# A change to a kernel

A Trainium2 kernel in Tile for eight cores. Each change is traced through the code before it is run; then its result is given, and at the end why.

## The inputs

From the reference program:

~~~python
kernel_name = 'mk_xattn_seq_d1_seqx_r2_8ccbed'
~~~

The reference program's inputs, by name, type and shape, before any split over the cores:

~~~text
x: bfloat16 [32, 512, 512]
ctx_1024: bfloat16 [32, 512, 512]
L0_xattn_q_norm_g: bfloat16 [512]
L0_xattn_q_norm_b: bfloat16 [512]
L0_xattn_kv_norm_g: bfloat16 [512]
L0_xattn_kv_norm_b: bfloat16 [512]
L0_xattn_Wq: bfloat16 [512, 512]
L0_xattn_Wk: bfloat16 [512, 512]
L0_xattn_Wv: bfloat16 [512, 512]
L0_xattn_Wo: bfloat16 [512, 512]
L0_xattn_bo: bfloat16 [512]
~~~

## The kernel

This version passes the check below.

~~~python
from contextlib import ExitStack
import concourse.bass as bass
import concourse.tile as tile
from concourse import mybir
from concourse.libnrt import (
    PhysicalAddress,
    get_dma_mask_from_physical,
    logical_to_physical_core_id,
)
from concourse.masks import make_identity
AF = mybir.ActivationFunctionType
ALU = mybir.AluOpType
ET = mybir.EngineType
BF = mybir.dt.bfloat16
F32 = mybir.dt.float32
NB = 4
EPS = 1e-5
SCALE = 1.0 / (32.0**0.5)
P = "L0_xattn_"
def input_shard_spec():
    return {
        "x": (("core_a", "core_b", "hbm"), None, None),
        "ctx_1024": (("core_a", "core_b", "hbm"), None, None),
    }
class Jobs:
    def __init__(self):
        self.items = []
    def add(self, release, due, cost, fn):
        self.items.append([release, due, len(self.items), cost, fn])
    def take(self, now, budget):
        while True:
            ready = [i for i in self.items if i[0] <= now]
            if not ready:
                return max(budget, 0.0) if budget > 0 else budget
            best = min(ready, key=lambda i: (i[1], i[2]))
            if budget <= 0 and best[1] > now:
                return budget
            self.items.remove(best)
            best[4]()
            budget -= best[3]
def kernel(tc, ins, outs):
    nc = tc.nc
    x, ctx, out = ins["x"], ins["ctx_1024"], outs[0]
    flat = lambda t: t.flatten().rearrange("(p f) -> p f", p=128)
    recv_d = nc.dram_tensor("recv_d", [3, 7, 128, 2048], BF)
    with (
        tc.sbuf_pool(name="const", bufs=1) as cp,
        tc.sbuf_pool(name="work", bufs=1) as wp,
        tc.psum_pool(name="psum", bufs=1) as pp,
        tc.manual_schedule(engines={ET.PE, ET.Activation, ET.DVE, ET.Pool, ET.SP}),
        ExitStack() as stack,
    ):
        xs = [cp.tile([128, 4, 512], BF, name=f"x{b}") for b in range(NB)]
        cs = [cp.tile([128, 4, 512], BF, name=f"c{b}") for b in range(NB)]
        W = {n: cp.tile([128, 4, 512], BF, name=n) for n in ("Wq", "Wk", "Wv", "Wo")}
        gb_raw = cp.tile([128, 4, 4], BF, name="gb_raw")
        gb = cp.tile([128, 4, 4], F32, name="gb")
        bo = cp.tile([128, 512], BF, name="bo")
        one0 = cp.tile([128, 128], BF, name="one0")
        ident = cp.tile([128, 128], BF, name="ident")
        neghalf = cp.tile([128, 4], F32, name="neghalf")
        recv = cp.tile([128, 7, 2048], BF, name="recv")
        rs = cp.tile([128, NB, 64], F32, name="rs")
        def load_tok(dst, src):
            nc.sync.dma_start(
                out=dst[:].rearrange("p n d -> p (n d)"), in_=flat(src)
            )
        def load_w(n):
            nc.sync.dma_start(
                out=W[n][:], in_=ins[P + n][:, :].rearrange("(d p) h -> p d h", p=128)
            )
        load_tok(cs[0], ctx[0])
        load_tok(xs[0], x[0])
        load_w("Wk")
        for k, n in enumerate(("q_norm_g", "q_norm_b", "kv_norm_g", "kv_norm_b")):
            nc.gpsimd.dma_start(
                out=gb_raw[:, k, :].unsqueeze(2),
                in_=ins[P + n][:].rearrange("(d p) -> p d", p=128).unsqueeze(2),
            )
        load_w("Wq")
        load_w("Wv")
        load_w("Wo")
        nc.vector.memset(bo[:], 0.0)
        nc.vector.memset(one0[:], 0.0)
        nc.vector.memset(one0[0:1, :], 1.0)
        nc.vector.memset(neghalf[:], -0.5)
        nc.sync.dma_start(out=bo[0:1, :], in_=ins[P + "bo"][:].unsqueeze(0))
        for b in range(1, NB):
            load_tok(cs[b], ctx[b])
            load_tok(xs[b], x[b])
        make_identity(nc, ident[:])
        tc_cc = stack.enter_context(
            tc.collective(
                replica_groups=[list(range(8))], shared_outs=[recv_d[:], recv[:]], sems=NB
            )
        )
        def misc(shape, dt=F32):
            return pp.tile(shape, dt, name="misc", tag="misc", bufs=4)
        QT, KT, VA, XT, CT, CTX, CTT, Y = {}, {}, {}, {}, {}, {}, {}, {}
        mv, rstd, nmr, xn = {}, {}, {}, {}
        def ln_stats(b, which, n):
            src = (xs if which == "x" else cs)[b]
            key = (b, which)
            if n == 0:
                mv[key] = wp.tile([128, 4, 2], F32, name="mv", tag="mv", bufs=4)
            st = wp.tile([128, 6], F32, name="st", tag="st", bufs=4)
            nc.vector.bn_stats(st[:], src[:, n, :])
            nc.vector.bn_aggr(mv[key][:, n, :], st[:])
        def ln_rstd(b, which):
            key = (b, which)
            ve = wp.tile([128, 4], F32, name="ve", tag="ve", bufs=4)
            rstd[key] = wp.tile([128, 4], F32, name="rstd", tag="rstd", bufs=4)
            nmr[key] = wp.tile([128, 4], F32, name="nmr", tag="nmr", bufs=4)
            nc.gpsimd.tensor_scalar(
                ve[:], mv[key][:, :, 1], EPS, 0.0, op0=ALU.add, op1=ALU.add
            )
            nc.gpsimd.tensor_tensor(rstd[key][:], ve[:], neghalf[:], op=ALU.pow)
            nc.gpsimd.tensor_scalar(
                ve[:], mv[key][:, :, 0], -1.0, 0.0, op0=ALU.mult, op1=ALU.add
            )
            nc.gpsimd.tensor_tensor(nmr[key][:], ve[:], rstd[key][:], op=ALU.mult)
            xn[key] = wp.tile([128, 4, 512], BF, name="xn", tag="xn" + which, bufs=1)
        def ln_norm(b, which, n, eng):
            key = (b, which)
            src = (xs if which == "x" else cs)[b]
            eng.tensor_scalar(
                xn[key][:, n, :],
                src[:, n, :],
                rstd[key][:, n : n + 1],
                nmr[key][:, n : n + 1],
                op0=ALU.mult,
                op1=ALU.add,
            )
        def job_xt(b, which, d2, act=False):
            T = XT if which == "x" else CT
            if d2 == 0:
                T[b] = wp.tile([128, 4, 512], BF, name="T" + which, tag="T" + which, bufs=1)
            ps = misc([128, 2, 512], BF)
            for j in range(2):
                d = d2 * 2 + j
                for n in range(4):
                    nc.tensor.transpose(
                        ps[:, j, n * 128 : n * 128 + 128],
                        xn[(b, which)][:, n, d * 128 : d * 128 + 128],
                        ident[:],
                    )
            k = 0 if which == "x" else 2
            for j in range(2):
                d = d2 * 2 + j
                g1, b1 = gb[:, k, d : d + 1], gb[:, k + 1, d : d + 1]
                if act and j == 1:
                    nc.scalar.activation(T[b][:, d, :], ps[:, j, :], AF.Identity, bias=b1, scale=g1)
                else:
                    nc.vector.tensor_scalar(T[b][:, d, :], ps[:, j, :], g1, b1, op0=ALU.mult, op1=ALU.add)
        def evac(dst, src, act=False):
            if act:
                nc.scalar.copy(dst, src)
            else:
                nc.vector.tensor_copy(dst, src)
        def job_qk(b, which, m, act=False):
            T, w, D = (XT, "Wq", QT) if which == "q" else (CT, "Wk", KT)
            D[(b, m)] = wp.tile([128, 512], BF, name=which + "T", tag=which + "T", bufs=6)
            ps = misc([128, 512])
            for d in range(4):
                nc.tensor.matmul(
                    ps[:], W[w][:, d, m * 128 : m * 128 + 128], T[b][:, d, :],
                    start=(d == 0), stop=(d == 3),
                )
            evac(D[(b, m)][:], ps[:], act)
        def job_v(b, c, act=False):
            if c == 0:
                VA[b] = wp.tile([128, 4, 16, 33], BF, name="VA", tag="VA", bufs=2)
                nc.gpsimd.memset(VA[b][:, :, :, 32:33], 1.0)
            ps = misc([128, 512])
            for d in range(4):
                nc.tensor.matmul(
                    ps[:], CT[b][:, d, c * 128 : c * 128 + 128], W["Wv"][:, d, :],
                    start=(d == 0), stop=(d == 3),
                )
            evac(VA[b][:, c, :, 0:32], ps[:].rearrange("p (h e) -> p h e", h=16), act)
        avps = {}
        def job_av(b, m, n2, half):
            if half == 0:
                avps[(b, m, n2)] = misc([128, 2, 4, 33])
            ps = avps[(b, m, n2)]
            n = n2 * 2 + half
            for hl in range(4):
                for c in range(4):
                    nc.tensor.matmul(
                        ps[:, half, hl, :],
                        PT[(b, m)][:, c, hl, n * 128 : n * 128 + 128],
                        VA[b][:, c, m * 4 + hl, :],
                        start=(c == 0), stop=(c == 3),
                    )
            if half == 1:
                if m == 0 and n2 == 0:
                    CTX[b] = wp.tile([128, 4, 512], BF, name="ctxo", tag="ctxo", bufs=1)
                r = rs[:, b, m * 16 + n2 * 8 : m * 16 + n2 * 8 + 8]
                nc.vector.reciprocal(r.rearrange("p (n h) -> p n h", n=2), ps[:, :, :, 32])
                nc.vector.tensor_tensor(
                    CTX[b][:, n2 * 2 : n2 * 2 + 2, m * 128 : m * 128 + 128].rearrange(
                        "p n (h e) -> p n h e", h=4
                    ),
                    ps[:, :, :, 0:32],
                    r.rearrange("p (n h) -> p n h", n=2).unsqueeze(3).to_broadcast([128, 2, 4, 32]),
                    op=ALU.mult,
                )
        def job_ct(b, m):
            if m == 0:
                CTT[b] = wp.tile([128, 4, 512], BF, name="ctt", tag="ctt", bufs=3)
            ps = misc([128, 512], BF)
            for n in range(4):
                nc.tensor.transpose(
                    ps[:, n * 128 : n * 128 + 128],
                    CTX[b][:, n, m * 128 : m * 128 + 128],
                    ident[:],
                )
            evac(CTT[b][:, m, :], ps[:])
        def job_wo(b, n):
            if n == 0:
                Y[b] = wp.tile([128, 4, 512], BF, name="y", tag="y", bufs=2)
            ps = misc([128, 512])
            for m in range(4):
                nc.tensor.matmul(
                    ps[:], CTT[b][:, m, n * 128 : n * 128 + 128], W["Wo"][:, m, :],
                    start=(m == 0), stop=False,
                )
            nc.tensor.matmul(ps[:], one0[:], bo[:], start=False, stop=True)
            ge = wp.tile([128, 512], F32, name="ge", tag="ge", bufs=3)
            nc.scalar.activation(ge[:], ps[:], AF.Gelu)
            nc.gpsimd.tensor_tensor(Y[b][:, n, :], ge[:], xs[b][:, n, :], op=ALU.add)
        cc = tc_cc
        def send(b):
            dst_t = recv if b == NB - 1 else recv_d
            for arm in tc.SwitchCoreId([ET.Pool, ET.SP], n=256):
                rank = arm.logical % 8
                if rank == 0:
                    total = 0
                    for r in range(1, 8):
                        ph = logical_to_physical_core_id(arm.logical + r, arm.node_id_4)
                        m = get_dma_mask_from_physical(ph, int(arm) % 128)
                        total += bin(m).count("1")
                    if b == 0:
                        cc.wait_entry_barrier(synchronizes=[recv_d[:], recv[:]])
                    nc.sync.dma_start(
                        out=flat(out[b]), in_=Y[b][:].rearrange("p n d -> p (n d)")
                    )
                    cc.wait_inc(cc.sems[b], total, acquire=[dst_t[:]])
                    for r in range(1, 8):
                        src = dst_t[:, r - 1, :] if b == NB - 1 else dst_t[b, r - 1]
                        nc.sync.dma_start(out=flat(out[4 * r + b]), in_=src)
                else:
                    me = int(arm) % 128
                    tgt = logical_to_physical_core_id(
                        arm.logical - arm.logical % 8, arm.node_id_4
                    )
                    pa = PhysicalAddress.from_phys(tgt, node_id=arm.node_id_4)
                    dst = dst_t[:, rank - 1, :] if b == NB - 1 else dst_t[b, rank - 1]
                    cc.remote_dma(
                        dst,
                        Y[b][:].rearrange("p n d -> p (n d)"),
                        remote_sem=cc.sems[b],
                        pid=pa.pnc,
                        routing_id=pa.rid,
                        dma_engine_mask=get_dma_mask_from_physical(me, tgt),
                    )
        for n in range(4):
            ln_stats(0, "c", n)
        ln_rstd(0, "c")
        for n in range(4):
            ln_stats(0, "x", n)
        nc.vector.tensor_copy(gb[:], gb_raw[:])
        for n in range(4):
            ln_norm(0, "c", n, nc.vector if n % 2 == 0 else nc.gpsimd)
        ln_rstd(0, "x")
        for n in range(4):
            ln_norm(0, "x", n, nc.vector if n % 2 == 0 else nc.gpsimd)
        for d2 in range(2):
            job_xt(0, "c", d2, act=True)
        job_qk(0, "k", 0, act=True)
        for d2 in range(2):
            job_xt(0, "x", d2, act=True)
        job_qk(0, "q", 0, act=True)
        jobs = Jobs()
        STEPS = 32 * NB
        PT = {}
        sps = {}
        def scores(t):
            b, s = divmod(t, 32)
            m, r = divmod(s, 8)
            c, pr = divmod(r, 2)
            ps = pp.tile([128, 2, 512], F32, name="S", tag="S", bufs=2)
            for j in range(2):
                hl = pr * 2 + j
                nc.tensor.matmul(
                    ps[:, j, :],
                    KT[(b, m)][hl * 32 : hl * 32 + 32, c * 128 : c * 128 + 128],
                    QT[(b, m)][hl * 32 : hl * 32 + 32, :],
                    start=True, stop=True,
                )
            sps[t] = ps
        def expo(t):
            b, s = divmod(t, 32)
            m, r = divmod(s, 8)
            c, pr = divmod(r, 2)
            if r == 0:
                PT[(b, m)] = wp.tile([128, 4, 4, 512], BF, name="PT", tag="PT", bufs=2)
            nc.scalar.activation(
                PT[(b, m)][:, c, pr * 2 : pr * 2 + 2, :], sps[t][:], AF.Exp, scale=SCALE
            )
        for b in range(NB):
            t0 = 32 * b
            if b > 0:
                for d2 in range(2):
                    jobs.add(t0 - 21, t0 - 14, 0.45, lambda b=b, d2=d2: job_xt(b, "c", d2))
                for d2 in range(2):
                    jobs.add(t0 - 17, t0 - 10, 0.45, lambda b=b, d2=d2: job_xt(b, "x", d2))
            for m in range(4):
                if b > 0 or m > 0:
                    jobs.add(t0 - 12, t0 + 8 * m - 4, 0.87, lambda b=b, m=m: job_qk(b, "k", m))
                    jobs.add(t0 - 12, t0 + 8 * m - 3, 0.87, lambda b=b, m=m: job_qk(b, "q", m))
            for c in range(4):
                jobs.add(t0 - 8, t0 + 3 + c, 0.87, lambda b=b, c=c: job_v(b, c))
            for m in range(4):
                e = t0 + 8 * m + 9
                for n2 in range(2):
                    for half in range(2):
                        k = n2 * 2 + half
                        jobs.add(e, e + 1 + k, 0.45, lambda b=b, m=m, n2=n2, half=half: job_av(b, m, n2, half))
                jobs.add(e + 5, e + 6, 0.22, lambda b=b, m=m: job_ct(b, m))
        gelu_at = {0: 76, 1: 76, 2: 108, 3: 999}
        budget = 0.0
        scores(0)
        for t in range(STEPS):
            b, s = divmod(t, 32)
            expo(t)
            if t + 1 < STEPS:
                scores(t + 1)
            if b + 1 < NB:
                if s < 4:
                    ln_stats(b + 1, "c", s)
                elif s < 8:
                    ln_stats(b + 1, "x", s - 4)
                if s == 4:
                    ln_rstd(b + 1, "c")
                if s == 8:
                    ln_rstd(b + 1, "x")
                if 5 <= s < 9:
                    ln_norm(b + 1, "c", s - 5, nc.gpsimd)
                if 9 <= s < 13:
                    ln_norm(b + 1, "x", s - 9, nc.gpsimd)
            budget = jobs.take(t, budget + 0.72)
            for bb in range(NB):
                if gelu_at[bb] == t:
                    for n in range(4):
                        job_wo(bb, n)
                    send(bb)
        jobs.take(10**6, 10**6)
        for n in range(4):
            job_wo(NB - 1, n)
        send(NB - 1)
~~~

## The check

Each version is built for the chip and then run in the instruction-level simulator with its race detector on. The run must end, and the outputs must be finite and agree with the reference within bounds. A version can fail by a data race, a semaphore race, a deadlock, NaN or inf, wrong values, a read of memory that it has not written, or a refusal by the build. The simulator fills memory that was never written with NaN and refuses most reads of bytes that still belong to an earlier tile. Tile gives a tile its slot at its first write; tiles of one tag take their slots in the order in which the code first writes them, while other ready work may be reordered; a deadlock over slots is found when the kernel is built.

## Change 1, to the kernel above

~~~diff
--- before.py
+++ after.py
@@ -56,7 +56,6 @@
         gb_raw = cp.tile([128, 4, 4], BF, name="gb_raw")
         gb = cp.tile([128, 4, 4], F32, name="gb")
         bo = cp.tile([128, 512], BF, name="bo")
-        one0 = cp.tile([128, 128], BF, name="one0")
         ident = cp.tile([128, 128], BF, name="ident")
         neghalf = cp.tile([128, 4], F32, name="neghalf")
         recv = cp.tile([128, 7, 2048], BF, name="recv")
@@ -69,33 +68,38 @@
             nc.sync.dma_start(
                 out=W[n][:], in_=ins[P + n][:, :].rearrange("(d p) h -> p d h", p=128)
             )
-        load_tok(cs[0], ctx[0])
-        load_tok(xs[0], x[0])
-        load_w("Wk")
         for k, n in enumerate(("q_norm_g", "q_norm_b", "kv_norm_g", "kv_norm_b")):
-            nc.gpsimd.dma_start(
+            nc.scalar.dma_start(
                 out=gb_raw[:, k, :].unsqueeze(2),
                 in_=ins[P + n][:].rearrange("(d p) -> p d", p=128).unsqueeze(2),
             )
+        for n in range(4):
+            nc.sync.dma_start(
+                out=xs[0][:, n, :], in_=x[0].rearrange("(p n) d -> p n d", n=4)[:, n, :]
+            )
+        for n in range(4):
+            nc.sync.dma_start(
+                out=cs[0][:, n, :], in_=ctx[0].rearrange("(p n) d -> p n d", n=4)[:, n, :]
+            )
         load_w("Wq")
+        load_w("Wk")
         load_w("Wv")
+        load_tok(cs[1], ctx[1])
+        load_tok(xs[1], x[1])
         load_w("Wo")
-        nc.vector.memset(bo[:], 0.0)
-        nc.vector.memset(one0[:], 0.0)
-        nc.vector.memset(one0[0:1, :], 1.0)
-        nc.vector.memset(neghalf[:], -0.5)
-        nc.sync.dma_start(out=bo[0:1, :], in_=ins[P + "bo"][:].unsqueeze(0))
-        for b in range(1, NB):
+        nc.sync.dma_start(out=bo[:], in_=ins[P + "bo"][:].unsqueeze(0).to_broadcast([128, 512]))
+        for b in range(2, NB):
             load_tok(cs[b], ctx[b])
             load_tok(xs[b], x[b])
+        nc.vector.memset(neghalf[:], -0.5)
         make_identity(nc, ident[:])
         tc_cc = stack.enter_context(
             tc.collective(
-                replica_groups=[list(range(8))], shared_outs=[recv_d[:], recv[:]], sems=NB
+                replica_groups=[list(range(8))], shared_outs=[recv_d[:], recv[:]], sems=NB + 1
             )
         )
         def misc(shape, dt=F32):
-            return pp.tile(shape, dt, name="misc", tag="misc", bufs=4)
+            return pp.tile(shape, dt, name="misc", tag="misc", bufs=2)
         QT, KT, VA, XT, CT, CTX, CTT, Y = {}, {}, {}, {}, {}, {}, {}, {}
         mv, rstd, nmr, xn = {}, {}, {}, {}
         def ln_stats(b, which, n):
@@ -106,31 +110,41 @@
             st = wp.tile([128, 6], F32, name="st", tag="st", bufs=4)
             nc.vector.bn_stats(st[:], src[:, n, :])
             nc.vector.bn_aggr(mv[key][:, n, :], st[:])
-        def ln_rstd(b, which):
+        def ln_rstd(b, which, lo=0, hi=4):
             key = (b, which)
+            if lo == 0:
+                rstd[key] = wp.tile([128, 4], F32, name="rstd", tag="rstd", bufs=4)
+                xn[key] = wp.tile([128, 4, 512], BF, name="xn", tag="xn" + which, bufs=1)
             ve = wp.tile([128, 4], F32, name="ve", tag="ve", bufs=4)
-            rstd[key] = wp.tile([128, 4], F32, name="rstd", tag="rstd", bufs=4)
+            nc.vector.tensor_scalar(
+                ve[:, lo:hi], mv[key][:, lo:hi, 1], EPS, None, op0=ALU.add
+            )
+            nc.gpsimd.tensor_tensor(
+                rstd[key][:, lo:hi], ve[:, lo:hi], neghalf[:, lo:hi], op=ALU.pow
+            )
+        def ln_shift(b, which):
+            key = (b, which)
+            t = wp.tile([128, 4], F32, name="nm", tag="nm", bufs=4)
             nmr[key] = wp.tile([128, 4], F32, name="nmr", tag="nmr", bufs=4)
             nc.gpsimd.tensor_scalar(
-                ve[:], mv[key][:, :, 1], EPS, 0.0, op0=ALU.add, op1=ALU.add
-            )
-            nc.gpsimd.tensor_tensor(rstd[key][:], ve[:], neghalf[:], op=ALU.pow)
-            nc.gpsimd.tensor_scalar(
-                ve[:], mv[key][:, :, 0], -1.0, 0.0, op0=ALU.mult, op1=ALU.add
-            )
-            nc.gpsimd.tensor_tensor(nmr[key][:], ve[:], rstd[key][:], op=ALU.mult)
-            xn[key] = wp.tile([128, 4, 512], BF, name="xn", tag="xn" + which, bufs=1)
-        def ln_norm(b, which, n, eng):
+                t[:], mv[key][:, :, 0], -1.0, 0.0, op0=ALU.mult, op1=ALU.add
+            )
+            nc.gpsimd.tensor_tensor(nmr[key][:], t[:], rstd[key][:], op=ALU.mult)
+        def ln_norm(b, which, n, pool=True):
             key = (b, which)
             src = (xs if which == "x" else cs)[b]
-            eng.tensor_scalar(
-                xn[key][:, n, :],
-                src[:, n, :],
-                rstd[key][:, n : n + 1],
-                nmr[key][:, n : n + 1],
-                op0=ALU.mult,
-                op1=ALU.add,
-            )
+            if pool:
+                nc.gpsimd.tensor_scalar(
+                    xn[key][:, n, :], src[:, n, :],
+                    rstd[key][:, n : n + 1], nmr[key][:, n : n + 1],
+                    op0=ALU.mult, op1=ALU.add,
+                )
+            else:
+                nc.vector.tensor_scalar(
+                    xn[key][:, n, :], src[:, n, :],
+                    mv[key][:, n, 0:1], rstd[key][:, n : n + 1],
+                    op0=ALU.subtract, op1=ALU.mult,
+                )
         def job_xt(b, which, d2, act=False):
             T = XT if which == "x" else CT
             if d2 == 0:
@@ -216,22 +230,32 @@
                     ident[:],
                 )
             evac(CTT[b][:, m, :], ps[:])
+        H, G = {}, {}
         def job_wo(b, n):
             if n == 0:
-                Y[b] = wp.tile([128, 4, 512], BF, name="y", tag="y", bufs=2)
+                H[b] = wp.tile([128, 4, 512], BF, name="h", tag="h", bufs=2)
             ps = misc([128, 512])
             for m in range(4):
                 nc.tensor.matmul(
                     ps[:], CTT[b][:, m, n * 128 : n * 128 + 128], W["Wo"][:, m, :],
-                    start=(m == 0), stop=False,
-                )
-            nc.tensor.matmul(ps[:], one0[:], bo[:], start=False, stop=True)
-            ge = wp.tile([128, 512], F32, name="ge", tag="ge", bufs=3)
-            nc.scalar.activation(ge[:], ps[:], AF.Gelu)
-            nc.gpsimd.tensor_tensor(Y[b][:, n, :], ge[:], xs[b][:, n, :], op=ALU.add)
+                    start=(m == 0), stop=(m == 3),
+                )
+            nc.vector.tensor_tensor(H[b][:, n, :], ps[:], bo[:], op=ALU.add)
+        def gelu(b, lo=0, hi=4, eng=None):
+            if lo == 0:
+                G[b] = wp.tile([128, 4, 512], BF, name="ge", tag="ge", bufs=2)
+                Y[b] = wp.tile([128, 4, 512], BF, name="y", tag="y", bufs=2)
+            nc.scalar.activation(G[b][:, lo:hi, :], H[b][:, lo:hi, :], AF.Gelu)
+            (eng or nc.gpsimd).tensor_tensor(
+                Y[b][:, lo:hi, :], G[b][:, lo:hi, :], xs[b][:, lo:hi, :], op=ALU.add
+            )
         cc = tc_cc
-        def send(b):
-            dst_t = recv if b == NB - 1 else recv_d
+        first_send = [True]
+        def send(b, piece=0, lo=0, hi=4):
+            last = b == NB - 1
+            dst_t = recv if last else recv_d
+            sem = cc.sems[b + piece]
+            L, R = lo * 512, hi * 512
             for arm in tc.SwitchCoreId([ET.Pool, ET.SP], n=256):
                 rank = arm.logical % 8
                 if rank == 0:
@@ -240,122 +264,174 @@
                         ph = logical_to_physical_core_id(arm.logical + r, arm.node_id_4)
                         m = get_dma_mask_from_physical(ph, int(arm) % 128)
                         total += bin(m).count("1")
-                    if b == 0:
+                    if first_send[0]:
                         cc.wait_entry_barrier(synchronizes=[recv_d[:], recv[:]])
                     nc.sync.dma_start(
-                        out=flat(out[b]), in_=Y[b][:].rearrange("p n d -> p (n d)")
-                    )
-                    cc.wait_inc(cc.sems[b], total, acquire=[dst_t[:]])
-                    for r in range(1, 8):
-                        src = dst_t[:, r - 1, :] if b == NB - 1 else dst_t[b, r - 1]
-                        nc.sync.dma_start(out=flat(out[4 * r + b]), in_=src)
+                        out=flat(out[b])[:, L:R],
+                        in_=Y[b][:].rearrange("p n d -> p (n d)")[:, L:R],
+                    )
+                    cc.wait_inc(
+                        sem, total, acquire=[recv[:, :, L:R] if last else recv_d[b]]
+                    )
+                    if last:
+                        for r in range(1, 8):
+                            nc.sync.dma_start(
+                                out=flat(out[4 * r + b])[:, L:R], in_=recv[:, r - 1, L:R]
+                            )
+                    else:
+                        for r in range(1, 8):
+                            nc.sync.dma_start(out=flat(out[4 * r + b]), in_=recv_d[b, r - 1])
                 else:
                     me = int(arm) % 128
                     tgt = logical_to_physical_core_id(
                         arm.logical - arm.logical % 8, arm.node_id_4
                     )
                     pa = PhysicalAddress.from_phys(tgt, node_id=arm.node_id_4)
-                    dst = dst_t[:, rank - 1, :] if b == NB - 1 else dst_t[b, rank - 1]
+                    dst = recv[:, rank - 1, L:R] if last else recv_d[b, rank - 1]
                     cc.remote_dma(
                         dst,
-                        Y[b][:].rearrange("p n d -> p (n d)"),
-                        remote_sem=cc.sems[b],
+                        Y[b][:].rearrange("p n d -> p (n d)")[:, L:R],
+                        remote_sem=sem,
                         pid=pa.pnc,
                         routing_id=pa.rid,
                         dma_engine_mask=get_dma_mask_from_physical(me, tgt),
                     )
+            first_send[0] = False
+        def tail():
+            b = NB - 1
+            H[b] = wp.tile([128, 4, 512], BF, name="h", tag="h", bufs=2)
+            acc = {}
+            for n2 in range(2):
+                acc[n2] = pp.tile([128, 2, 512], F32, name="S", tag="S", bufs=3)
+                for j in range(2):
+                    n = n2 * 2 + j
+                    for m in range(3):
+                        nc.tensor.matmul(
+                            acc[n2][:, j, :], CTT[b][:, m, n * 128 : n * 128 + 128],
+                            W["Wo"][:, m, :], start=(m == 0), stop=False,
+                        )
+            warm = wp.tile([128, 1], F32, name="warm", tag="warm", bufs=1)
+            nc.scalar.activation(warm[:], neghalf[:, 0:1], AF.Gelu)
+            for n2 in range(2):
+                for half in range(2):
+                    job_av(b, 3, n2, half)
+            for n2 in range(2):
+                ps = misc([128, 2, 128], BF)
+                for j in range(2):
+                    n = n2 * 2 + j
+                    nc.tensor.transpose(
+                        ps[:, j, :], CTX[b][:, n, 384:512], ident[:]
+                    )
+                evac(CTT[b][:, 3, n2 * 256 : n2 * 256 + 256], ps[:].rearrange("p j q -> p (j q)"))
+                for j in range(2):
+                    n = n2 * 2 + j
+                    nc.tensor.matmul(
+                        acc[n2][:, j, :], CTT[b][:, 3, n * 128 : n * 128 + 128],
+                        W["Wo"][:, 3, :], start=False, stop=True,
+                    )
+                for j in range(2):
+                    n = n2 * 2 + j
+                    nc.vector.tensor_tensor(H[b][:, n, :], acc[n2][:, j, :], bo[:], op=ALU.add)
+                    gelu(b, n, n + 1, nc.vector)
+                send(b, n2, n2 * 2, n2 * 2 + 2)
+        nc.vector.tensor_copy(gb[:], gb_raw[:])
+        for n in range(4):
+            ln_stats(0, "x", n)
+            if n % 2 == 1:
+                ln_rstd(0, "x", n - 1, n + 1)
         for n in range(4):
             ln_stats(0, "c", n)
-        ln_rstd(0, "c")
+            ln_norm(0, "x", n, pool=False)
+            if n % 2 == 1:
+                ln_rstd(0, "c", n - 1, n + 1)
+        for d2 in range(2):
+            job_xt(0, "x", d2, act=True)
         for n in range(4):
-            ln_stats(0, "x", n)
-        nc.vector.tensor_copy(gb[:], gb_raw[:])
-        for n in range(4):
-            ln_norm(0, "c", n, nc.vector if n % 2 == 0 else nc.gpsimd)
-        ln_rstd(0, "x")
-        for n in range(4):
-            ln_norm(0, "x", n, nc.vector if n % 2 == 0 else nc.gpsimd)
+            ln_norm(0, "c", n, pool=False)
+        job_qk(0, "q", 0, act=True)
         for d2 in range(2):
             job_xt(0, "c", d2, act=True)
         job_qk(0, "k", 0, act=True)
-        for d2 in range(2):
-            job_xt(0, "x", d2, act=True)
-        job_qk(0, "q", 0, act=True)
         jobs = Jobs()
-        STEPS = 32 * NB
+        GR = 16 * NB
         PT = {}
         sps = {}
-        def scores(t):
-            b, s = divmod(t, 32)
-            m, r = divmod(s, 8)
-            c, pr = divmod(r, 2)
-            ps = pp.tile([128, 2, 512], F32, name="S", tag="S", bufs=2)
-            for j in range(2):
-                hl = pr * 2 + j
-                nc.tensor.matmul(
-                    ps[:, j, :],
-                    KT[(b, m)][hl * 32 : hl * 32 + 32, c * 128 : c * 128 + 128],
-                    QT[(b, m)][hl * 32 : hl * 32 + 32, :],
-                    start=True, stop=True,
-                )
-            sps[t] = ps
-        def expo(t):
-            b, s = divmod(t, 32)
-            m, r = divmod(s, 8)
-            c, pr = divmod(r, 2)
-            if r == 0:
+        def scores(g):
+            b, s = divmod(g, 16)
+            m, c = divmod(s, 4)
+            for pr in range(2):
+                ps = pp.tile([128, 2, 512], F32, name="S", tag="S", bufs=3)
+                sps[(g, pr)] = ps
+                for j in range(2):
+                    hl = pr * 2 + j
+                    nc.tensor.matmul(
+                        ps[:, j, :],
+                        KT[(b, m)][hl * 32 : hl * 32 + 32, c * 128 : c * 128 + 128],
+                        QT[(b, m)][hl * 32 : hl * 32 + 32, :],
+                        start=True, stop=True,
+                    )
+        def expo(g):
+            b, s = divmod(g, 16)
+            m, c = divmod(s, 4)
+            if c == 0:
                 PT[(b, m)] = wp.tile([128, 4, 4, 512], BF, name="PT", tag="PT", bufs=2)
-            nc.scalar.activation(
-                PT[(b, m)][:, c, pr * 2 : pr * 2 + 2, :], sps[t][:], AF.Exp, scale=SCALE
-            )
+            for pr in range(2):
+                nc.scalar.activation(
+                    PT[(b, m)][:, c, pr * 2 : pr * 2 + 2, :], sps[(g, pr)][:], AF.Exp, scale=SCALE
+                )
         for b in range(NB):
-            t0 = 32 * b
+            g0 = 16 * b
             if b > 0:
                 for d2 in range(2):
-                    jobs.add(t0 - 21, t0 - 14, 0.45, lambda b=b, d2=d2: job_xt(b, "c", d2))
+                    jobs.add(g0 - 11, g0 - 7, 0.53, lambda b=b, d2=d2: job_xt(b, "c", d2))
                 for d2 in range(2):
-                    jobs.add(t0 - 17, t0 - 10, 0.45, lambda b=b, d2=d2: job_xt(b, "x", d2))
+                    jobs.add(g0 - 9, g0 - 5, 0.53, lambda b=b, d2=d2: job_xt(b, "x", d2))
             for m in range(4):
                 if b > 0 or m > 0:
-                    jobs.add(t0 - 12, t0 + 8 * m - 4, 0.87, lambda b=b, m=m: job_qk(b, "k", m))
-                    jobs.add(t0 - 12, t0 + 8 * m - 3, 0.87, lambda b=b, m=m: job_qk(b, "q", m))
+                    jobs.add(g0 - 8, g0 + 4 * m - 3, 1.06, lambda b=b, m=m: job_qk(b, "k", m))
+                    jobs.add(g0 - 6, g0 + 4 * m - 2, 1.06, lambda b=b, m=m: job_qk(b, "q", m))
             for c in range(4):
-                jobs.add(t0 - 8, t0 + 3 + c, 0.87, lambda b=b, c=c: job_v(b, c))
+                jobs.add(g0 - 6, g0 + 1 + c, 1.06, lambda b=b, c=c: job_v(b, c))
             for m in range(4):
-                e = t0 + 8 * m + 9
+                if b == NB - 1 and m == 3:
+                    continue
+                e = g0 + 4 * m + 5
                 for n2 in range(2):
                     for half in range(2):
-                        k = n2 * 2 + half
-                        jobs.add(e, e + 1 + k, 0.45, lambda b=b, m=m, n2=n2, half=half: job_av(b, m, n2, half))
-                jobs.add(e + 5, e + 6, 0.22, lambda b=b, m=m: job_ct(b, m))
-        gelu_at = {0: 76, 1: 76, 2: 108, 3: 999}
+                        jobs.add(e, e + n2 * 2 + half, 0.41,
+                                 lambda b=b, m=m, n2=n2, half=half: job_av(b, m, n2, half))
+                jobs.add(e + 4, e + 4, 0.27, lambda b=b, m=m: job_ct(b, m))
+            if b < NB - 1:
+                for n in range(4):
+                    jobs.add(g0 + 22, g0 + 23 + n, 1.06, lambda b=b, n=n: job_wo(b, n))
+        gelu_at = {38: (0, 1), 60: (2,)}
         budget = 0.0
         scores(0)
-        for t in range(STEPS):
-            b, s = divmod(t, 32)
-            expo(t)
-            if t + 1 < STEPS:
-                scores(t + 1)
+        for g in range(GR):
+            b, s = divmod(g, 16)
+            expo(g)
             if b + 1 < NB:
                 if s < 4:
                     ln_stats(b + 1, "c", s)
+                    if s == 3:
+                        ln_rstd(b + 1, "c")
+                        ln_shift(b + 1, "c")
+                        for n in range(4):
+                            ln_norm(b + 1, "c", n)
                 elif s < 8:
                     ln_stats(b + 1, "x", s - 4)
-                if s == 4:
-                    ln_rstd(b + 1, "c")
-                if s == 8:
-                    ln_rstd(b + 1, "x")
-                if 5 <= s < 9:
-                    ln_norm(b + 1, "c", s - 5, nc.gpsimd)
-                if 9 <= s < 13:
-                    ln_norm(b + 1, "x", s - 9, nc.gpsimd)
-            budget = jobs.take(t, budget + 0.72)
-            for bb in range(NB):
-                if gelu_at[bb] == t:
-                    for n in range(4):
-                        job_wo(bb, n)
+                    if s == 7:
+                        ln_rstd(b + 1, "x")
+                        ln_shift(b + 1, "x")
+                        for n in range(4):
+                            ln_norm(b + 1, "x", n)
+            budget = jobs.take(g, budget + 1.6)
+            if g in gelu_at:
+                for bb in gelu_at[g]:
+                    gelu(bb)
                     send(bb)
+                budget = jobs.take(g, budget + 3.0)
+            if g + 1 < GR:
+                scores(g + 1)
         jobs.take(10**6, 10**6)
-        for n in range(4):
-            job_wo(NB - 1, n)
-        send(NB - 1)
+        tail()
~~~

### Trace

1. The diff in order.
- Constants: `one0` goes.
- Loads: the norm vectors move to `nc.scalar.dma_start`; `xs[0]`, `cs[0]` load in four slices each; `bo` is broadcast over 128 partitions.
- `sems=NB + 1`; `misc` goes from 4 to 2 buffers.
- LayerNorm: `ln_rstd` gains `lo, hi`; `ln_shift` (tag `nm`) is new; `ln_norm` has a Pool and a DVE form.
- `job_wo` writes `H` (tag `h`, 2 buffers); a new `gelu` writes `G` and `Y` (2 each).
- `send` gains `piece, lo, hi`; `tail()` is new.
- `S` goes from 2 to 3 buffers; loops run over 64 groups; all job releases, dues and costs change; `job_wo` becomes a job; `gelu_at = {38: (0, 1), 60: (2,)}`; `scores(g + 1)` moves behind the jobs.

2. Loads and bias. `flat` gives partition p the rows 4p..4p+3, and `"(p n) d -> p n d", n=4` gives the same rows. `bo` is now written on all 128 partitions, which the DVE add in `job_wo` reads. That add has one PSUM input (`ps`) and one SBUF input (`bo`), within the one-PSUM-input limit that the Trainium skill's PSUM page gives for VectorE.

3. PSUM space. `misc` is at most 2048 bytes, one bank: 2 banks. `S` is `[128, 2, 512]` fp32, two banks: 6. Total 8 of 8.

4. SBUF space. Constants: 3 x 16384 + 28672 + 1024 + 1024 + under 1 KiB, about 80240 bytes. Work: xn 8192, T 8192, qT and kT 12288, VA 8448, PT 32768, ctxo 4096, ctt 12288, h/ge/y 24576, small under 1 KiB: about 111650. The sum is about 191900 bytes, below the 208 KiB usable. Closed.

5. LayerNorm. Do halves read unset columns? `ln_rstd(0, "x", 0, 2)` writes columns 0 and 1 of `ve` and `rstd`, the second call columns 2 and 3; `ln_norm` follows both calls. The DVE form is (x - mean) * rstd; the Pool form is x*rstd + nmr with nmr = -mean*rstd. Both agree. Closed by `lo:hi` on every operand.

6. Two `misc` slots with `job_av` holding one between halves. Can two such tiles be open together? Dues e, e+1, e+2, e+3 keep each half pair in order, and the next m starts at e+4. At most one is held; jobs in between use the other slot, which DVE empties. Slots come from a free pool, so no cycle appears.

7. `PT`, 2 buffers. `expo(g0+4m+8)` needs PT(b,m) back; its last reader has due e+3 = g0+4m+8. `if budget <= 0 and best[1] > now` forces it in the take of that same group, ahead of `scores(g + 1)` on PE. Nothing before it on PE waits for that exponential. Closed.

8. Other single-buffer tags. CT: k(b-1,3) due g0-7 ties with xt c(b) due g0-7 and has the lower sequence number. XT: q(b-1,3) due g0-6 precedes g0-5. CTX: ct(b-1,3) due g0+5 precedes the first write of CTX[b], due g0+6. Closed.

9. Does `gelu(bb)` at its group find all four slices of `H[bb]`? `jobs.add(g0 + 22, g0 + 23 + n, 1.06, ... job_wo(b, n))`.
- b=0: release 22, dues 23..26, before 38. Good.
- b=2: release 54, dues 55..58, before 60. Good.
- b=1: release 38, dues 39, 40, 41, 42. `gelu(1)` is issued at g=38, right after `jobs.take(38, ...)`. None of the four is forced by then; only spare budget can run them.

10. Budget at take 38. Thirty-nine takes of 1.6 give 62.4; unused budget is carried, so only costs matter. Work with due at most 38, all forced:
- b=0: qk 6.36, v 4.24, av 6.56, ct 1.08, wo 4.24 = 22.48.
- b=1: xt 2.12, qk 8.48, v 4.24, av 6.56, ct 1.08 = 22.48.
- b=2: xt 2.12, six qk 6.36, v 4.24, two av 0.82 = 13.54.
The sum is 58.50, leaving at most 3.90. In due order: wo(1,0), av due 39, wo(1,1), av due 40, wo(1,2) cost 1.06*3 + 0.82 = 4.00, so budget is -0.10 before wo(1,3), and due 42 > 38 returns. Thus wo(1,3) cannot run, even in the best case.

11. Closer count. At 36 the budget sum is 59.2. Ready work due by 38 without av(2,0) and ct(1,3) is 57.41, leaving 1.79, which k(2,3) and q(2,3) spend: -0.33. At 37: 1.27, less ct(1,3) 0.27 and three av halves 1.23: -0.23. At 38: 1.37, wo(1,0) gives 0.31, wo(1,1) gives -0.75, return. So `H[1]` exists, with slices 0 and 1 written, and slices 2 and 3 not.

12. What follows. `gelu(1)` runs `nc.scalar.activation(G[b][:, lo:hi, :], H[b][:, lo:hi, :], AF.Gelu)` over 0:4. `H[1]` takes the second `h` slot, because `H[0]` is still held for its own gelu at 38. No earlier tile of the tag used that slot, so slices 2 and 3 were never written. The writes by wo(1,2) and wo(1,3) come later in program order, so they become writes after the read, not producers. The `+ 3.0` budget comes after `send` and does not help.

13. Tail and send, briefly. `acc[n2][:, j, :]` puts each open accumulation in its own bank, so no `start` clears another's bits. `jobs.take(10**6, 10**6)` drains ct(3,0..2) before the tail reads `CTT`, and m=3 is written by the tail. `cc.sems[b + piece]` uses 3 and 4 for the two pieces, and `NB + 1` gives five. `H[3]`, `G[3]` and `Y[3]` are written slice by slice before use. No fault found.

14. Weighing. Steps 9 to 12 give one certain fault on every schedule, since the job order is fixed when the kernel is traced: the gelu of batch 1 reads half of `H[1]` before anything wrote it. The bytes are NaN fill, so NaN would also follow into `Y[1]` and the output, but the read of unwritten memory is met first. Forecast: the run fails at that activation.

Verdict before the run: it reads memory that it has not written, or goes out of bounds (chance of passing: 3 in 100).

### Result

The version read memory that it had not written, or went out of bounds.

~~~text
concourse.bass_interp.WorkerFailure: Worker process crashed during simulation: 1 (exit code 1), 2 (exit code 1), 3 (exit code 1), 4 (exit code 1), 5 (exit code 1), 6 (exit code 1), 7 (exit code 1), 8 (exit code 1)
Worker 1 raised RuntimeError: Attempt to read data for sbuf tensor h_1742 (id: 146) accessed memory that's partially uninitialized
(The other workers' errors are in this exception's `raised`, and on stderr.)
~~~

## Trying a fix

Steps 9 to 12 already found this fault. The tensor `h_1742` is of tag `h`, by those steps `H[1]`, which `gelu(1)` reads at group 38 although its last `job_wo` is due only at 42. Moving the `gelu_at` key to 42 forces all four writes first; key 60 already follows due 58.

~~~diff
--- before.py
+++ after.py
@@ -405,5 +405,5 @@
                 for n in range(4):
                     jobs.add(g0 + 22, g0 + 23 + n, 1.06, lambda b=b, n=n: job_wo(b, n))
-        gelu_at = {38: (0, 1), 60: (2,)}
+        gelu_at = {42: (0, 1), 60: (2,)}
         budget = 0.0
         scores(0)
~~~

`jobs.take(42, ...)` cannot return while a job due by 42 is ready, so all slices of `H[1]` precede `gelu(1)`. `H[0]` and `H[1]` fill the two `h` slots until then; `H[2]` is first written from group 54. The extra 3.0 now runs mostly batch 3 jobs, for which the `kT` count is at most six and `VA[1]` is already read. The remaining risk is a hidden fault in the send or the tail. Chance of passing: 80 in 100.

The patched version passed the check.

The pass confirms that `gelu(1)` at group 42 reads four written slices. The patch cures the fault; it was not run on a chip. It changes one key and keeps every other part of the change. It gives up the earlier point: batches 0 and 1 start their gelu and send four groups later, and `H[0]` waits too. Dues of at most 38 for the four `job_wo(1, n)` would be another mend, which no run tested.

## Why change 1 failed

`Jobs.take` forces only ready jobs whose due has come; any other needs a positive budget. A read at a fixed group is therefore safe only if every producer is due by that group, or its run is otherwise assured. The original kernel needed no such match for the `job_wo` calls: it called all four `job_wo(bb, n)` directly before `send(bb)`. It needed one for the `job_ct` jobs that write `CTT`, and had it: the last is due at 71 for batch 1, before step 76, and at 103 for batch 2, before step 108. A chip would be harmed too: by the code's order the gelu takes bytes that do not hold the projection, so half of batch 1 is wrong (not run).

The trace in hindsight. Step 9 found the mismatch, and steps 10 and 11 decided it; all three hold. The bound of step 10 leaves 3.90 against 4.00 even before `job_qk(2, "k", 3)`, due 41 as well, is counted, so it is a best case. The message's "partially" fits step 12, where two slices of the tile are written and two are not. Steps 2 to 8 and 13 found no other fault, and the patched version passed with all the lines they rest on unchanged.

To carry over. When a consumer moves to a fixed loop index while its producers become budgeted jobs, compare each producer's release and due with that index, and add up the budget for any producer due later.
